# Layout of the semaphore declarations for the query and gate stages, and of the list of late constant loads

A Trainium2 kernel in raw Bass, reviewed for correctness before it was run.

## The reference

~~~python
import numpy as np
import jax
import jax.numpy as jnp
def _softmax(x, axis=-1):
    return jax.nn.softmax(x, axis=axis)
def _gelu(x):
    return jax.nn.gelu(x, approximate=True)
def _silu(x):
    return jax.nn.silu(x)
def _sigmoid(x):
    return jax.nn.sigmoid(x)
def _layernorm(x, axis=-1, eps=1e-05):
    m = jnp.mean(x, axis=axis, keepdims=True)
    v = jnp.var(x, axis=axis, keepdims=True)
    return (x - m) / jnp.sqrt(v + eps)
def _scatter_add(tgt, idx, src, axis=0):
    return tgt.at[idx].add(src)
def _segment_sum(src, seg, n):
    return jax.ops.segment_sum(src, seg, n)
kernel_name = 'mk_decoder_postln_d1_seqx_r2_f0848a'
def setup_inputs(seed: int=0):
    np.random.seed(seed)
    _w = jnp.asarray
    def _rec_inputs():
        import jax
        import jax.numpy as jnp
        _rk = jax.random.key(seed)
        x = -0.0003929 + 0.9999 * jax.random.normal(jax.random.fold_in(_rk, 1), (16, 256, 2048), jnp.float32)
        _lenS = 256 - jax.random.randint(jax.random.fold_in(_rk, 7), (16,), 0, max(1, 256 // 4) + 1, jnp.int32)
        _lenS2 = 256 - jax.random.randint(jax.random.fold_in(_rk, 8), (16,), 0, max(1, 256 // 4) + 1, jnp.int32)
        _ctx_4096P = jax.random.normal(jax.random.fold_in(_rk, 11), (16, 16, 2048), jnp.float32)
        _ctx_4096c = jax.random.dirichlet(jax.random.fold_in(_rk, 511), 0.3 * jnp.ones((16,), jnp.float32), (16, 256))
        _ctx_4096t = jnp.einsum('bsk,bkd->bsd', _ctx_4096c, _ctx_4096P)
        _ctx_4096t = _ctx_4096t * jax.lax.rsqrt(jnp.mean(jnp.square(_ctx_4096t)) + 1e-12) * 0.953939
        ctx_4096 = 2.81802e-05 + 1.00001 * (_ctx_4096t + 0.3 * jax.random.normal(jax.random.fold_in(_rk, 611), (16, 256, 2048), jnp.float32))
        return (x, ctx_4096)
    x, ctx_4096 = _rec_inputs()
    def _L0_attn_setup():
        import jax, jax.numpy as jnp
        import numpy as np
        HDC_DIM = 2048
        N_HEADS = 4
        HEAD_DIM = HDC_DIM // N_HEADS
        def _ste_sign(w):
            alpha = jnp.mean(jnp.abs(w), axis=-1, keepdims=True)
            hard = alpha * jnp.sign(w)
            hard = jnp.where(hard == 0, alpha, hard)
            return jax.lax.stop_gradient(hard - w) + w
        key = jax.random.key(seed)
        kx, kq, kk, kv = jax.random.split(key, 4)
        B, T = (4, 1024)
        x = jax.random.normal(kx, (B, T, HDC_DIM), dtype=jnp.float32)
        bv_q = jax.random.normal(kq, (N_HEADS, HEAD_DIM), dtype=jnp.float32) * 0.02
        bv_k = jax.random.normal(kk, (N_HEADS, HEAD_DIM), dtype=jnp.float32) * 0.02
        bv_v = jax.random.normal(kv, (N_HEADS, HEAD_DIM), dtype=jnp.float32) * 0.02
        return {'x': x, 'bv_q': bv_q, 'bv_k': bv_k, 'bv_v': bv_v}
    _L0_attn_all = _L0_attn_setup()
    _L0_attn_in = {k: v for k, v in _L0_attn_all.items() if k in ('bv_q', 'bv_k', 'bv_v')}
    del _L0_attn_all
    def _L0_xattn_setup():
        import jax, jax.numpy as jnp
        import numpy as np
        DIM = 256
        HEADS = 8
        DIM_HEAD = 64
        HIDDEN = HEADS * DIM_HEAD
        SCALE = DIM_HEAD ** (-0.5)
        key = jax.random.key(seed)
        ks = jax.random.split(key, 9)
        b, n = (8, 2048)
        std = 1.0 / np.sqrt(DIM)
        return {'q': jax.random.normal(ks[0], (b, DIM, n), jnp.float32), 'k': jax.random.normal(ks[1], (b, DIM, n), jnp.float32), 'v': jax.random.normal(ks[2], (b, DIM, n), jnp.float32), 'Wq': jax.random.normal(ks[3], (HIDDEN, DIM), jnp.float32) * std, 'Wk': jax.random.normal(ks[4], (HIDDEN, DIM), jnp.float32) * std, 'Wv': jax.random.normal(ks[5], (HIDDEN, DIM), jnp.float32) * std, 'Wo': jax.random.normal(ks[6], (DIM, HIDDEN), jnp.float32) * (1.0 / np.sqrt(HIDDEN)), 'bo': jax.random.normal(ks[7], (DIM,), jnp.float32) * 0.01, 'g': jnp.ones((1, DIM, 1), jnp.float32)}
    _L0_xattn_all = _L0_xattn_setup()
    _L0_xattn_in = {k: v for k, v in _L0_xattn_all.items() if k in ('Wq', 'Wk', 'Wv', 'Wo', 'bo', 'g')}
    del _L0_xattn_all
    def _L0_ffn_setup():
        import jax, jax.numpy as jnp
        import numpy as np
        LORA_SCALE = 16.0 / jnp.sqrt(16.0)
        TOP_K = 2
        key = jax.random.key(seed)
        k1, k2, k3, k4 = jax.random.split(key, 4)
        B_, S, D, O, E, R = (4, 1024, 2048, 2048, 4, 16)
        x = jax.random.normal(k1, (B_, S, D), dtype=jnp.float32)
        router_w = jax.random.normal(k2, (E, D), dtype=jnp.float32) * 0.02
        A = jax.random.normal(k3, (E, R, D), dtype=jnp.float32) * 0.02
        B = jax.random.normal(k4, (O,), dtype=jnp.float32)
        B = jax.random.normal(k4, (E, O, R), dtype=jnp.float32) * 0.02
        return {'x': x, 'router_w': router_w, 'A': A, 'B': B}
    _L0_ffn_all = _L0_ffn_setup()
    _L0_ffn_in = {k: v for k, v in _L0_ffn_all.items() if k in ('router_w', 'A', 'B')}
    del _L0_ffn_all
    return {'x': x, 'ctx_4096': ctx_4096, 'L0_attn_bv_q': _L0_attn_in['bv_q'], 'L0_attn_bv_k': _L0_attn_in['bv_k'], 'L0_attn_bv_v': _L0_attn_in['bv_v'], 'L0_xattn_Wq': _L0_xattn_in['Wq'], 'L0_xattn_Wk': _L0_xattn_in['Wk'], 'L0_xattn_Wv': _L0_xattn_in['Wv'], 'L0_xattn_Wo': _L0_xattn_in['Wo'], 'L0_xattn_bo': _L0_xattn_in['bo'], 'L0_xattn_g': _L0_xattn_in['g'], 'L0_ffn_router_w': _L0_ffn_in['router_w'], 'L0_ffn_A': _L0_ffn_in['A'], 'L0_ffn_B': _L0_ffn_in['B']}
def reference(x, ctx_4096, L0_attn_bv_q, L0_attn_bv_k, L0_attn_bv_v, L0_xattn_Wq, L0_xattn_Wk, L0_xattn_Wv, L0_xattn_Wo, L0_xattn_bo, L0_xattn_g, L0_ffn_router_w, L0_ffn_A, L0_ffn_B):
    import jax
    import jax.numpy as jnp
    def _L0_attn_ref(x, bv_q, bv_k, bv_v):
        import jax, jax.numpy as jnp
        import numpy as np
        HDC_DIM = 2048
        N_HEADS = 4
        HEAD_DIM = HDC_DIM // N_HEADS
        def _ste_sign(w):
            alpha = jnp.mean(jnp.abs(w), axis=-1, keepdims=True)
            hard = alpha * jnp.sign(w)
            hard = jnp.where(hard == 0, alpha, hard)
            return jax.lax.stop_gradient(hard - w) + w
        B, T, D = x.shape
        H, HD = (N_HEADS, HEAD_DIM)
        scale = HD ** (-0.5)
        q_bind = _ste_sign(bv_q)
        k_bind = _ste_sign(bv_k)
        v_bind = _ste_sign(bv_v)
        xh = x.reshape(B, T, H, HD)
        Q = xh * q_bind
        K = xh * k_bind
        V = xh * v_bind
        scores = jnp.einsum('bthd,bshd->bhts', Q, K) * scale
        causal = jnp.tril(jnp.ones((T, T), dtype=bool))
        attn = jnp.where(causal, jax.nn.sigmoid(scores * 4.0), 0.0)
        out = jnp.einsum('bhts,bshd->bthd', attn, V)
        return out.reshape(B, T, D)
    def _L0_xattn_ref(q, k, v, Wq, Wk, Wv, Wo, bo, g):
        import jax, jax.numpy as jnp
        import numpy as np
        DIM = 256
        HEADS = 8
        DIM_HEAD = 64
        HIDDEN = HEADS * DIM_HEAD
        SCALE = DIM_HEAD ** (-0.5)
        b = q.shape[0]
        qh = jnp.einsum('bcn,oc->bon', q, Wq).reshape(b, HEADS, DIM_HEAD, -1)
        kh = jnp.einsum('bcn,oc->bon', k, Wk).reshape(b, HEADS, DIM_HEAD, -1)
        vh = jnp.einsum('bcn,oc->bon', v, Wv).reshape(b, HEADS, DIM_HEAD, -1)
        qh = jax.nn.softmax(qh, axis=-2) * SCALE
        kh = jax.nn.softmax(kh, axis=-1)
        context = jnp.einsum('bhdn,bhen->bhde', kh, vh)
        out = jnp.einsum('bhde,bhdn->bhen', context, qh)
        out = out.reshape(b, HIDDEN, -1)
        out = jnp.einsum('bcn,oc->bon', out, Wo) + bo[None, :, None]
        norm = jnp.maximum(jnp.sqrt(jnp.sum(out * out, axis=1, keepdims=True)), 1e-12)
        return out / norm * g * np.sqrt(DIM)
    def _L0_ffn_ref(x, router_w, A, B):
        import jax, jax.numpy as jnp
        import numpy as np
        LORA_SCALE = 16.0 / jnp.sqrt(16.0)
        TOP_K = 2
        D = x.shape[-1]
        flat = x.reshape(-1, D)
        logits = flat @ router_w.T
        topk_vals, topk_idx = jax.lax.top_k(logits, TOP_K)
        sparse = jnp.full_like(logits, -jnp.inf)
        rows = jnp.arange(logits.shape[0])[:, None]
        sparse = sparse.at[rows, topk_idx].set(topk_vals)
        gates = jax.nn.softmax(sparse, axis=-1)
        mid = jnp.einsum('tf,erf->ter', flat, A)
        all_deltas = jnp.einsum('ter,eor->teo', mid, B) * LORA_SCALE
        delta = jnp.einsum('te,teo->to', gates, all_deltas)
        return delta.reshape(*x.shape[:-1], -1)
    x = _layernorm(x + _L0_attn_ref(x, L0_attn_bv_q, L0_attn_bv_k, L0_attn_bv_v), axis=-1)
    x = _layernorm(x + _L0_xattn_ref(x, ctx_4096, ctx_4096, L0_xattn_Wq, L0_xattn_Wk, L0_xattn_Wv, L0_xattn_Wo, L0_xattn_bo, L0_xattn_g), axis=-1)
    x = _layernorm(x + _L0_ffn_ref(x, L0_ffn_router_w, L0_ffn_A, L0_ffn_B), axis=-1)
    return x
_drawn_inputs = setup_inputs
def setup_inputs(seed=0):
    import zlib
    import numpy as np
    out = dict(_drawn_inputs(seed))
    spreads = {'L0_xattn_g': (1.0, 0.2)}
    factors = {'L0_attn_bv_q': 64.0, 'L0_attn_bv_k': 64.0}
    for name, (base, spread) in spreads.items():
        noise = np.random.default_rng([zlib.crc32(name.encode()), seed]).standard_normal(out[name].shape)
        drawn = base * np.exp(spread * noise) if base else spread * noise
        out[name] = jnp.asarray(drawn.astype(out[name].dtype))
    for name, factor in factors.items():
        out[name] = (out[name] * factor).astype(out[name].dtype)
    return out
~~~

## The kernel before

This version passed the check below.

Parts that the change does not touch are left out, as marked.

~~~python
from contextlib import ExitStack
import numpy as np
import concourse.bass as bass
from concourse import mybir
F32 = mybir.dt.float32
F32R = mybir.dt.float32r
ACT = mybir.ActivationFunctionType
ALU = mybir.AluOpType
AX = mybir.AxisListType
P = 128
B, T, D = 16, 256, 2048
H, HD = 4, 512
CT_, NT_, DT_ = T // P, D // P, HD // P
HID, LH, LD = 512, 8, 64
OT_ = HID // P
E, R, ER = 4, 16, 64
TOP_K = 2
KEY_ORDER = [range(4)] * 3 + [(0, 2, 3, 1)]
AH = 4
ARW = ER + E
CH = 4
LN_EPS = 1e-5
LORA_SCALE = 16.0 / 16.0 ** 0.5
HI, LO = 0, 1
def bank_of(stage, n, m=0):
    return {"qk": 4, "av": 6 + m, "k": m, "g": 5, "mt": 4 if n < 3 else 7,
            "et": m % 2 if n < 2 else (5, 1, 6, 7)[m] if n == 2 else 6 + m % 2,
            "q": n % 3, "qt": 3 + n % 2, "y": 5 + 2 * (n % 2), "yt": 6,
            "x2t": 6 + n % 2, "mid": 5, "midt": 3, "gated": 2, "delta": (6, 7, 5, 4)[n % 4]}[stage]
def products(ffn, rest):
    def heads(s, n, k):
        return [(s, n, m) for m in range(k)]
    ffn_a = [("x2t", j, 0) for j in range(8)] + [("mid", 0, 0)] if ffn else []
    midt = [("midt", 0, 0)] if ffn else []
    ffn_b = [("gated", 0, 0)] if ffn else []
    ffn_c = [("delta", k, 0) for k in range(8)] if ffn else []
    if not rest:
        return ffn_a + midt + ffn_b + ffn_c
    deltas = [ffn_c[:CH], ffn_c[CH:]]
    def turned(s, *cs):
        return [("et", s, c) for c in cs]
    out = [("qk", 0, 0)] + heads("k", 0, 4) + heads("av", 0, 2) + ffn_a + turned(0, 0, 1) + [("qk", 1, 0)]
    out += midt + [("g", 0, 0)] + turned(0, 2, 3) + ffn_b + heads("k", 1, 4) + heads("mt", 0, 3) + deltas[0]
    out += heads("av", 1, 2) + turned(1, 0, 1) + [("qk", 2, 0), ("g", 1, 0)] + turned(1, 2, 3)
    out += heads("av", 2, 2) + [("qk", 3, 0)] + heads("k", 2, 4) + heads("mt", 1, 3) + deltas[1]
    out += heads("av", 3, 2) + turned(2, 0, 1) + heads("k", 3, 4) + [("g", 2, 0)] + turned(2, 2, 3)
    out += turned(3, 0, 1) + [("g", 3, 0)] + heads("mt", 2, 3) + turned(3, 2, 3) + heads("mt", 3, 3)
    for s in range(NT_):
        out += [("q", s, 0), ("qt", s, 0)]
    return out + [(s, p, 0) for p in range(NT_ // 2) for s in ("y", "yt")]
def uses(order):
    count, at = [0] * 8, {}
    for job in order:
        b = bank_of(*job)
        count[b] += 1
        at[job] = count[b]
    return count, at
FIRST, FIRST_AT = uses(products(False, True))
EACH, EACH_AT = uses(products(True, True))
_, END_AT = uses(products(True, False))
def use_number(i, stage, n=0, m=0):
    job = (stage, n, m)
    b = bank_of(*job)
    if isinstance(i, int) and i == 0:
        return FIRST_AT[job]
    if isinstance(i, int) and i == B:
        return FIRST[b] + (B - 1) * EACH[b] + END_AT[job]
    return i * EACH[b] + (FIRST[b] - EACH[b] + EACH_AT[job])
def use_before(i, stage, n=0, m=0):
    b = bank_of(stage, n, m)
    if isinstance(i, int) and i == 0:
        return None
    return i * EACH[b] + (FIRST[b] - 2 * EACH[b] + EACH_AT[(stage, n, m)])
def build(nc, x, xt, ctx, ctxt, bv_v, b_cols, wqt, wkt, wvt, wot, bo, g, art, bt, out):
    with ExitStack() as stack:
        def sb(name, shape, dt=F32):
            return stack.enter_context(nc.sbuf_tensor(name, shape, dt))
        def sem(name):
            return stack.enter_context(nc.semaphore(name))
        wq = sb("wq", [P, CT_, 2, HID], F32R)
        wk = sb("wk", [P, CT_, 2, HID], F32R)
        wv = sb("wv", [P, CT_, HID])
        wo = sb("wo", [P, OT_, T])
        ar = sb("ar", [P, NT_, 2, ARW], F32R)
        b2 = sb("b2", [P, D], F32R)
        vb = sb("vb", [P, D])
        dcol = sb("dcol", [P, NT_])
        bo8 = sb("bo8", [P, T])
        ident = sb("ident", [P, P])
        halfmask = sb("halfmask", [P, 3, P])
        pairmask = sb("pairmask", [P, P])
        before = sb("before", [P, E, E])
        minus_half = sb("minus_half", [P, 2])
        g16 = sb("g16", [P, CT_])
        alpha = sb("alpha", [P, 3, H])
        cols = sb("cols", [P, 3, NT_])
        cols_tmp = sb("cols_tmp", [P, 3, NT_])
        xa = sb("xa", [P, CT_, D])
        x2 = sb("x2", [P, CT_, D])
        raw = sb("raw", [P, 2, 1024])
        xt_part = sb("xt_part", [P, 2, 2, 2, T], F32R)
        xd_part = sb("xd_part", [P, 2, 2, 2, T], F32R)
        xn_part = sb("xn_part", [P, 2, CT_, HD], F32R)
        prob = sb("prob", [P, 3, P])
        prob_part = sb("prob_part", [P, 2, 3, P], F32R)
        c_part = sb("c_part", [P, 2, CT_, D], F32R)
        ct_part = sb("ct_part", [P, NT_, 2, T], F32R)
        e_buf = sb("e_buf", [P, D])
        t_part = sb("t_part", [P, 2, 2, 512], F32R)
        m_part = sb("m_part", [P, OT_, 2, T], F32R)
        xv = sb("xv", [P, CT_, HD])
        ybuf = sb("ybuf", [P, 4, T])
        gs = sb("gs", [P, T])
        gt = sb("gt", [P, CT_, P])
        cx = sb("cx", [P, P])
        midt = ybuf[:, 0, :]
        md = sb("md", [P, CT_, ARW])
        msum = ybuf[:, 3, :]
        gated = ybuf[:, 1, :].rearrange("p (t a e) -> p t a e", t=CT_, a=2)
        gated_part = m_part[:, OT_ - 1, :, :].rearrange("p s (t n) -> p s t n", t=CT_)
        kmax4 = sb("kmax4", [P, CH])
        knmax = sb("knmax", [P, 1])
        kden4 = sb("kden4", [P, CH])
        kden = sb("kden", [P, 1])
        krden = sb("krden", [P, 1])
        qmin = sb("qmin", [P, 2, LH])
        qden = sb("qden", [P, 2, LH])
        qrden = sb("qrden", [P, 2, LH])
        yss = sb("yss", [P, 2, 2])
        ln_gate = sb("ln_gate", [P, 1])
        yssm = sb("yssm", [P, 2])
        yr = sb("yr", [P, 2, 2])
        stats = sb("stats", [P, 3, CT_, CH, 6])
        mv = sb("mv", [P, 3, CT_, 2])
        ve = sb("ve", [P, 3, CT_])
        rstd = sb("rstd", [P, 3, CT_])
        nmr = sb("nmr", [P, 3, CT_])
        ggt = sb("ggt", [P, CT_, E, E])
        geq = sb("geq", [P, CT_, E, E])
        grank = sb("grank", [P, CT_, E])
        gmax = sb("gmax", [P, CT_])
        gdif = sb("gdif", [P, CT_, E])
        gexp = sb("gexp", [P, CT_, E])
        gsum = sb("gsum", [P, CT_])
        ps = [stack.enter_context(nc.psum_tensor(f"bank{b}", [P, 512], F32)) for b in range(8)]
        def bank(stage, n=0, m=0):
            return ps[bank_of(stage, n, m)]
        bank_full = [sem(f"bank_full{b}") for b in range(8)]
        bank_free = [sem(f"bank_free{b}") for b in range(8)]
        def full(i, stage, n=0, m=0):
            return bank_full[bank_of(stage, n, m)], use_number(i, stage, n, m)
        def freed(i, stage, n=0, m=0):
            return bank_free[bank_of(stage, n, m)], use_number(i, stage, n, m)
        cols_loaded = sem("cols_loaded")
        wk_loaded, vb_loaded, late_loaded = sem("wk_loaded"), sem("vb_loaded"), sem("late_loaded")
        ident_made = sem("ident_made")
        pool_made = sem("pool_made")
        abs_made, abs_summed = sem("abs_made"), sem("abs_summed")
        setup_dve = sem("setup_dve")
        wk_ready, vb_ready, weights_ready = sem("wk_ready"), sem("vb_ready"), sem("weights_ready")
        raw_loaded = [sem(f"raw_loaded{k}") for k in range(2)]
        raw_used = sem("raw_used")
        x_loaded = [sem(f"x_loaded{k}") for k in range(CH)]
        stored = sem("stored")
        xt_hi, xt_d, xt_lo = sem("xt_hi"), sem("xt_d"), sem("xt_lo")
        qk_half = sem("qk_half")
        xn_hi, xn_lo = sem("xn_hi"), sem("xn_lo")
        prob_step, prob_ready = sem("prob_step"), sem("prob_ready")
        xt_dhi = sem("xt_dhi")
        c_hi, c_lo = sem("c_hi"), sem("c_lo")
        ct_hi, ct_lo = sem("ct_hi"), sem("ct_lo")
        kmax_step, kmax_ready = sem("kmax_step"), sem("kmax_ready")
        kden_step, krden_ready = sem("kden_step"), sem("krden_ready")
        et_hi, g_chunk = sem("et_hi"), sem("g_chunk")
        m_hi, m_lo = sem("m_hi"), sem("m_lo")
        ln_stats = [sem(f"ln_stats{k}") for k in range(3)]
        ln_var = [sem(f"ln_var{k}") for k in range(3)]
        ln_rstd = [sem(f"ln_rstd{k}") for k in range(3)]
        ln_nmr = [sem(f"ln_nmr{k}") for k in range(3)]
        ln_done = [sem(f"ln_done{k}") for k in range(3)]
        x1_hi, x1_lo, xv_made = sem("x1_hi"), sem("x1_lo"), sem("xv_made")
        q_min, q_sub, q_exp, q_sum, q_rden, q_norm = sem("q_min"), sem("q_sub"), sem("q_exp"), sem("q_sum"), sem("q_rden"), sem("q_norm")
        qt_hi = sem("qt_hi")
        y_made, y_square, y_guard, y_r = sem("y_made"), sem("y_square"), sem("y_guard"), sem("y_r")
        x2t_hi, mid_used = sem("x2t_hi"), sem("mid_used")
        gate_step, gate_diff, gate_exp, gated_ready = sem("gate_step"), sem("gate_diff"), sem("gate_exp"), sem("gated_ready")
        gated_hi, gate_norm = sem("gated_hi"), sem("gate_norm")
        gate_order = sem("gate_order")
        x2_normed, x3_begun = sem("x2_normed"), sem("x3_begun")
        RAW = [("xt", 0), ("c", 0), ("c", 1), ("c", 2), ("c", 3), ("xt", 1),
               ("ct", 0), ("ct", 1), ("ct", 2), ("ct", 3), ("xt", 2), ("xt", 3)]
        NRAW = len(RAW)
        def raw_slot(kind, k):
            return raw[:, RAW.index((kind, k)) % 2, :]
        def raw_arrived(i, kind, k):
            n = RAW.index((kind, k))
            return raw_loaded[n % 2], i * (16 * NRAW // 2) + 16 * (n // 2 + 1)
        w_staged = ybuf[:].rearrange("p a t -> p (a t)")
        ar_staged = x2[:, 0, 0:NT_ * ARW]
        block = stack.enter_context(nc.Block())
        def rounds(engine_type, first, heads, linear, rest):
            first()
            heads(0, False)
            with nc.Fori(1, B, engines=(engine_type,), hint_back_edge=True) as i:
                linear(i - 1, i)
                heads(i, True)
            linear(B - 1, None)
            rest(B)
        @block.sync
        def _(sp):
            sp.dma_start(cols[:].rearrange("p v n -> p (v n)"), b_cols).then_inc(cols_loaded, 16)
            def consts():
                sp.dma_start(w_staged, wkt).then_inc(wk_loaded, 16)
                sp.dma_start(vb[:], bv_v).then_inc(vb_loaded, 16)
            def late_consts():
                sp.wait_ge(wk_ready, 1)
                for dst, src in ((w_staged, wqt), (wv[:], wvt), (wo[:], wot), (ar_staged, art), (x2[:, 1, :], bt), (bo8[:], bo),
                                 (g16[:], g)):
                    sp.dma_start(dst, src).then_inc(late_loaded, 16)
            def load_raw(i, kind, k):
                n = RAW.index((kind, k))
                if not (isinstance(i, int) and i == 0 and n < 2):
                    sp.wait_ge(raw_used, i * NRAW + (n - 1))
                src = {"xt": xt, "c": ctx, "ct": ctxt}[kind]
                sp.dma_start(raw[:, n % 2, :], src[i, k]).then_inc(raw_loaded[n % 2], 16)
            def load_x(i, h):
                if not isinstance(i, int):
                    sp.wait_ge(bank_free[bank_of("yt", 2 * h + 1)], use_before(i, "yt", 2 * h + 1))
                sp.dma_start(xa[:, :, h * HD:(h + 1) * HD], x[i, h]).then_inc(x_loaded[h], 16)
            def ahead(i):
                load_raw(i, *RAW[0])
                load_raw(i, *RAW[1])
                if isinstance(i, int):
                    consts()
                load_raw(i, *RAW[2])
                load_x(i, 0)
                load_raw(i, *RAW[3])
                load_raw(i, *RAW[4])
                load_x(i, 1)
                load_raw(i, *RAW[5])
                load_x(i, 2)
                load_raw(i, *RAW[6])
                load_x(i, 3)
            def store(i):
                for t in range(CT_):
                    sp.wait_ge(ln_done[2], (i - 1) * CT_ + t + 1)
                    sp.dma_start(out[i - 1, t], x2[:, t, :]).then_inc(stored, 16)
            def heads(i, ffn):
                for n in range(7, NRAW):
                    load_raw(i, *RAW[n])
                if ffn:
                    store(i)
                else:
                    late_consts()
            rounds(mybir.EngineType.SP, lambda: ahead(0), heads,
                   lambda i, nxt: ahead(nxt) if nxt is not None else None, store)
            sp.wait_ge(stored, 16 * CT_ * B)
        @block.tensor
        def _(pe):
            mm = nc.tensor.matmul
            def free(i, stage, n=0, m=0):
                v = use_number(i, stage, n, m) - 1
                if not (isinstance(v, int) and v <= 0):
                    pe.wait_ge(bank_free[bank_of(stage, n, m)], v)
            def three(dst, stat, mov, first, last):
                mm(dst, stat(HI), mov(HI), start=first, stop=False)
                mm(dst, stat(HI), mov(LO), start=False, stop=False)
                return mm(dst, stat(LO), mov(HI), start=False, stop=last)
            def qk(i, h):
                free(i, "qk", h)
                dst = bank("qk", h)
                for half in range(2):
                    pe.wait_ge(xt_lo, i * 8 + 2 * h + half + 1)
                    pe.wait_ge(xt_d, i * 8 + 2 * h + half + 1)
                    for dt in range(2):
                        for s in range(CT_):
                            def stat(p):
                                return xt_part[:, half, p, dt, s * P:(s + 1) * P]
                            def mov(p):
                                return xd_part[:, half, p, dt, :]
                            o = dst[:, s * T:(s + 1) * T]
                            first = half == 0 and dt == 0 and s == 0
                            mm(o, stat(HI), mov(HI), start=first, stop=False, skip_group_check=True)
                            mm(o, stat(HI), mov(LO), start=False, stop=False, skip_group_check=True)
                            last = mm(o, stat(LO), mov(HI), start=False, stop=half == 1 and dt == 1,
                                      skip_group_check=True)
                    last.then_inc(qk_half if half == 0 else bank_full[bank_of("qk", h)], 1)
            def av(i, h):
                pe.wait_ge(prob_ready, i * H + h + 1)
                pe.wait_ge(xn_lo, (i * H + h) * 2 + 2)
                for t in range(CT_):
                    free(i, "av", h, t)
                    for s in range(t + 1):
                        last = three(bank("av", h, t)[:, :], lambda p: prob_part[:, p, s + t, :],
                                     lambda p: xn_part[:, p, s, :], s == 0, s == t)
                    last.then_inc(bank_full[bank_of("av", h, t)], 1)
            def kproj(i, h, between=()):
                for c in KEY_ORDER[h]:
                    if h == 0:
                        pe.wait_ge(c_lo, i * 2 * CH + 2 * c + 2)
                    free(i, "k", h, c)
                    for k in range(CT_):
                        last = three(bank("k", h, c)[:, :], lambda p: wk[:, k, p, h * P:(h + 1) * P],
                                     lambda p: c_part[:, p, k, c * 512:(c + 1) * 512], k == 0, k == CT_ - 1)
                    last.then_inc(bank_full[bank_of("k", h, c)], 1)
                    for at, what in between:
                        if at == c:
                            what()
            def keys_turned(i, h, c):
                pe.wait_ge(*freed(i, "k", h, c))
                free(i, "et", h, c)
                for n in range(4):
                    last = nc.tensor.transpose(bank("et", h, c)[:, n * P:(n + 1) * P],
                                               e_buf[:, (4 * c + n) * P:(4 * c + n + 1) * P], ident[:])
                last.then_inc(bank_full[bank_of("et", h, c)], 1)
            def context(i, h, c, turn=None):
                if h == 0:
                    pe.wait_ge(ct_lo, i * CH + c + 1)
                if c == 0:
                    free(i, "g", h)
                pe.wait_ge(*freed(i, "et", h, c))
                if turn is not None:
                    keys_turned(i, *turn)
                for n in range(4):
                    last = three(bank("g", h)[:, 0:T], lambda p: t_part[:, c % 2, p, n * P:(n + 1) * P],
                                 lambda p: ct_part[:, 4 * c + n, p, :], c == 0 and n == 0, c == 3 and n == 3)
                last.then_inc(g_chunk if c < 3 else bank_full[bank_of("g", h)], 1)
            def contexts(i, h):
                context(i, h, 0, (h, 2))
                context(i, h, 1, (h, 3))
                context(i, h, 2)
                context(i, h, 3)
            def mt(i, h, s):
                free(i, "mt", h, s)
                dst = bank("mt", h, s)
                if s == 0:
                    pe.wait_ge(*freed(i, "g", h))
                    for k in range(CT_):
                        last = nc.tensor.transpose(dst[:, k * P:(k + 1) * P], gs[:, k * P:(k + 1) * P], ident[:])
                elif s == 1:
                    for k in range(CT_):
                        last = mm(dst[:, 0:P], wv[:, k, h * P:(h + 1) * P], gt[:, k, :], start=k == 0,
                                  stop=k == CT_ - 1)
                else:
                    last = mm(dst[:, 0:T], cx[:], wo[:, h, :], start=True, stop=True)
                last.then_inc(bank_full[bank_of("mt", h, s)], 1)
            def x2_turned(i, j):
                pe.wait_ge(ln_done[1], (i - 1) * CH + j // 2 + 1)
                pe.wait_ge(x2_normed, (i - 1) * CH + j // 2 + 1)
                free(i, "x2t", j)
                for dt in range(2):
                    for t in range(CT_):
                        o = (dt * CT_ + t) * P
                        last = nc.tensor.transpose(bank("x2t", j)[:, o:o + P],
                                                   x2[:, t, (2 * j + dt) * P:(2 * j + dt + 1) * P], ident[:])
                last.then_inc(bank_full[bank_of("x2t", j)], 1)
            def x2_down(i):
                for j in range(8):
                    pe.wait_ge(*freed(i, "x2t", j))
                    if j < 6:
                        x2_turned(i, j + 2)
                    if j == 0:
                        free(i, "mid")
                    for dt in range(2):
                        last = three(bank("mid")[0:ARW, 0:T], lambda p: ar[:, 2 * j + dt, p, :],
                                     lambda p: t_part[:, j % 2, p, dt * T:(dt + 1) * T],
                                     j == 0 and dt == 0, j == 7 and dt == 1)
                    last.then_inc(mid_used if j < 7 else bank_full[bank_of("mid", 0)], 1)
            def mid_transpose(i):
                pe.wait_ge(*freed(i, "mid"))
                free(i, "midt")
                for t in range(CT_):
                    last = nc.tensor.transpose(bank("midt")[:, t * P:t * P + ARW], midt[0:ARW, t * P:(t + 1) * P],
                                               ident[0:ARW, 0:ARW])
                last.then_inc(bank_full[bank_of("midt", 0)], 1)
            def gated_transpose(i):
                pe.wait_ge(gated_ready, i * 4)
                free(i, "gated")
                for t in range(CT_):
                    last = nc.tensor.transpose(bank("gated")[:, t * P:(t + 1) * P],
                                               gated[:, t, :, :].rearrange("p a e -> p (a e)"), ident[:])
                last.then_inc(bank_full[bank_of("gated", 0)], 1)
            def delta(i, ks):
                for k in ks:
                    if k == 0:
                        pe.wait_ge(*freed(i, "gated"))
                    t, c = divmod(k, CH)
                    free(i, "delta", k)
# ... lines 389 to 400 left out
            def linear(i, nxt):
                for s in range(3, NT_ + 7):
# ... lines 403 to 409 left out
                    if 0 <= n < NT_:
                        pe.wait_ge(q_norm, i * NT_ + n + 1)
                        free(i, "qt", n)
                        for j in range(OT_):
# ... lines 414 to 512 left out
        def _(act):
# ... lines 514 to 528 left out
            def tanh(i, h):
                act.wait_ge(*full(i, "qk", h))
                if not (isinstance(i, int) and i == 0 and h == 0):
                    act.wait_ge(prob_ready, i * H + h)
                src = bank("qk", h)
                activation(prob[:, 0:2, :].rearrange("p a t -> p (a t)"), src[:, 0:T], ACT.Tanh,
                           scale=2.0 * HD ** -0.5)
                activation(prob[:, 2, :], src[:, T + P:2 * T], ACT.Tanh,
                           scale=2.0 * HD ** -0.5).then_inc(bank_free[bank_of("qk", h)], 1)
            def c_split_hi(i, c):
# ... lines 539 to 598 left out
            def gates_exp(i):
                act.wait_ge(gate_diff, i)
                activation(gexp[:], gdif[:], ACT.Exp).then_inc(gate_exp, 1)
            def gated_hi_part(i):
                act.wait_ge(*full(i, "gated"))
# ... lines 604 to 610 left out
            def x2_norm(i, c):
                if c == 0:
                    act.wait_ge(ln_nmr[1], i)
                cols = slice(c * 512, (c + 1) * 512)
                activation(x2[:, 1, cols], x2[:, 1, cols], ACT.Identity, bias=nmr[:, 1, 1:2],
                           scale=rstd[:, 1, 1:2]).then_inc(x2_normed, 1)
            def q_exps(i, s):
                act.wait_ge(q_sub, i * NT_ + s + 1)
                if s >= 4:
                    act.wait_ge(*full(i, "qt", s - 4))
# ... lines 621 to 629 left out
                rest = e_buf[:, o + AH * LD:o + 512]
                activation(rest, rest, ACT.Exp, scale=-1.0).then_inc(q_exp, 1)
            def linear(i, nxt):
                ahead = {4: lambda: xt_split_hi(nxt, 0), 6: lambda: c_split_hi(nxt, 0),
# ... lines 634 to 765 left out
        def _(pool):
# ... lines 767 to 839 left out
            def q_normed(i, n):
                pool.wait_ge(q_rden, i * NT_ + n + 1)
                v = e_buf[:, (n % 4) * 512:(n % 4 + 1) * 512].rearrange("p (h d) -> p h d", h=LH)
                tt(v, v, qrden[:, n % 2, :].unsqueeze(2).to_broadcast([P, LH, LD]),
                   ALU.mult).then_inc(q_norm, 1)
            def x3_norm(i, t):
                if t == 0:
                    pool.wait_ge(ln_nmr[2], i)
                    pool.sem_inc(x3_begun, 1)
                nc.gpsimd.tensor_scalar(x2[:, t, :], x2[:, t, :], rstd[:, 2, t:t + 1], nmr[:, 2, t:t + 1],
                                        ALU.mult, ALU.add).then_inc(ln_done[2], 1)
            def linear(i, nxt):
# ... lines 852 to 907 left out
        def _(dve):
            v = nc.vector
            done = [0]
            def link(ins):
                done[0] += 1
                ins.then_inc(setup_dve, 1)
                dve.wait_ge(setup_dve, done[0])
            def split(dst, src, k, sign=1.0):
                s3 = src.rearrange("p (k n) -> p k n", k=k)
                if sign != 1.0:
                    link(v.tensor_scalar(s3, s3, sign, None, ALU.mult))
                link(v.tensor_copy(dst[:, :, HI, :], s3))
                link(v.tensor_tensor(dst[:, :, LO, :], s3, dst[:, :, HI, :].bitcast(F32), ALU.subtract))
            def alpha_and_dcol():
                dve.wait_ge(abs_summed, 1)
# ... lines 923 to 945 left out
            def wk_split():
                dve.wait_ge(wk_loaded, 16)
                split(wk, w_staged, CT_, -1.0)
                dve.sem_inc(wk_ready, 1)
            def late_split():
                dve.wait_ge(late_loaded, 16 * 7)
                split(wq, w_staged, CT_, -1.0)
                split(ar, ar_staged, NT_)
                link(v.tensor_copy(b2[:], x2[:, 1, :]))
                link(v.tensor_tensor(b2[ER:P, :], x2[ER:P, 1, :], b2[ER:P, :].bitcast(F32), ALU.subtract))
                link(v.tensor_scalar(bo8[:], bo8[:], 1.0 / LH, None, ALU.mult))
                link(v.tensor_scalar(g16[:], g16[:], float(T) ** 0.5, None, ALU.mult))
                dve.sem_inc(weights_ready, 1)
            def xt_split_d(i, h, halves=range(2)):
                dve.wait_ge(*raw_arrived(i, "xt", h))
                for half in halves:
# ... lines 962 to 968 left out
                    for dt in range(2):
                        src = raw_slot("xt", h)[:, half * 512 + dt * T:half * 512 + (dt + 1) * T]
                        col = h * DT_ + half * 2 + dt
                        v.tensor_scalar(xd_part[:, half, HI, dt, :], src, dcol[:, col:col + 1], None,
                                        ALU.mult).then_inc(xt_dhi, 1)
                    for dt in range(2):
                        src = raw_slot("xt", h)[:, half * 512 + dt * T:half * 512 + (dt + 1) * T]
                        col = h * DT_ + half * 2 + dt
                        dve.wait_ge(xt_dhi, i * 16 + (2 * h + half) * 2 + dt + 1)
                        last = v.scalar_tensor_tensor(xd_part[:, half, LO, dt, :], src, dcol[:, col:col + 1],
                                                      xd_part[:, half, HI, dt, :].bitcast(F32), ALU.mult,
                                                      ALU.subtract)
# ... lines 981 to 1021 left out
            def m_add(i, h):
                dve.wait_ge(*full(i, "mt", h, 2))
                v.tensor_tensor(msum, bank("mt", h, 2)[:, 0:T], bo8[:],
                                ALU.add).then_inc(bank_free[bank_of("mt", h)], 1)
            def m_lo_part(i, h):
# ... lines 1027 to 1055 left out
            def gates(i):
                r = i - 1
                n = [0]
                def step(ins):
                    n[0] += 1
                    ins.then_inc(gate_step, 1)
                    dve.wait_ge(gate_step, r * 8 + n[0])
                dve.wait_ge(*freed(i, "midt"))
                logits = md[:, :, ER:ARW]
                step(v.tensor_reduce(gmax[:], logits, AX.X, ALU.max))
                v.tensor_tensor(gdif[:], logits, gmax[:].unsqueeze(2).to_broadcast([P, CT_, E]),
                                ALU.subtract).then_inc(gate_diff, 1)
                other = logits.unsqueeze(2).to_broadcast([P, CT_, E, E])
                own = logits.unsqueeze(3).to_broadcast([P, CT_, E, E])
# ... lines 1070 to 1075 left out
                step(v.tensor_reduce(grank[:], ggt[:], AX.X, ALU.add))
                dve.wait_ge(gate_exp, i)
                step(v.scalar_tensor_tensor(gexp[:], grank[:], TOP_K - 0.5, gexp[:], ALU.is_lt, ALU.mult))
                step(v.tensor_reduce(gsum[:], gexp[:], AX.X, ALU.add))
                step(v.reciprocal(gsum[:], gsum[:]))
                assert n[0] == 8
            def gate_mid(i):
# ... lines 1083 to 1086 left out
                for t in range(CT_):
                    for a in range(2):
                        v.scalar_tensor_tensor(gated[:, t, a, :].rearrange("p (e r) -> p e r", e=E),
                                               md[:, t, 0:ER].rearrange("p (e r) -> p e r", e=E), LORA_SCALE,
                                               gdif[:, t, :].unsqueeze(2).to_broadcast([P, E, R]),
                                               ALU.mult, ALU.mult).then_inc(gated_ready, 1)
            def gated_lo_part(i):
                dve.wait_ge(gated_hi, i)
# ... lines 1095 to 1097 left out
            def ffn_add(i, k):
                t, c = divmod(k, CH)
                cols = slice(c * 512, (c + 1) * 512)
                dve.wait_ge(*full(i, "delta", k))
                v.tensor_tensor(x2[:, t, cols], x2[:, t, cols], bank("delta", k)[:, :],
                                ALU.add).then_inc(bank_free[bank_of("delta", k)], 1)
            def ffn_stats(i, k):
                t, c = divmod(k, CH)
                dve.wait_ge(*freed(i, "delta", k))
                v.bn_stats(stats[:, 2, t, c, :], x2[:, t, c * 512:(c + 1) * 512]).then_inc(ln_stats[2], 1)
            def q_min_sub(i, s, between=None):
                dve.wait_ge(*full(i, "q", s))
                src = bank("q", s)[:, :].rearrange("p (h d) -> p h d", h=LH)
                v.tensor_reduce(qmin[:, s % 2, :], src, AX.X, ALU.min).then_inc(q_min, 1)
                if between is not None:
                    between()
                dve.wait_ge(q_min, i * NT_ + s + 1)
                if s >= 4:
                    dve.wait_ge(*full(i, "qt", s - 4))
                else:
                    dve.wait_ge(*full(i, "et", 3, s))
                v.tensor_tensor(e_buf[:, (s % 4) * 512 + AH * LD:(s % 4 + 1) * 512].rearrange(
                                    "p (h d) -> p h d", h=LH - AH), src[:, AH:LH, :],
                                qmin[:, s % 2, AH:LH].unsqueeze(2).to_broadcast([P, LH - AH, LD]),
                                ALU.subtract).then_inc(q_sub, 1)
            def q_sums(i, n):
                dve.wait_ge(q_exp, i * NT_ + n + 1)
                v.tensor_reduce(qden[:, n % 2, AH:LH],
                                e_buf[:, (n % 4) * 512 + AH * LD:(n % 4 + 1) * 512].rearrange(
                                    "p (h d) -> p h d", h=LH - AH), AX.X, ALU.add).then_inc(q_sum, 1)
            def q_factors(i, n):
                dve.wait_ge(q_sum, i * NT_ + n + 1)
                if n >= 2:
                    dve.wait_ge(q_norm, i * NT_ + n - 1)
                v.reciprocal(qrden[:, n % 2, :], qden[:, n % 2, :]).then_inc(q_rden, 1)
            def x2_norm(i, c):
                ln_apply(x2, 1, 0, slice(c * 512, (c + 1) * 512))
            def linear(i, nxt):
                ahead = {4: lambda: xt_split_d(nxt, 0)}
                for s in range(3, NT_ + 8):
# ... lines 1138 to 1168 left out
                    if a == 0 and 0 <= q < NT_ // 2:
                        cols = slice(q * T, (q + 1) * T)
                        dve.wait_ge(*full(i, "yt", q))
                        v.scalar_tensor_tensor(x2[:, 0, cols], bank("yt", q)[:, 0:T], g16[:, 0:1], xa[:, 0, cols],
                                               ALU.mult, ALU.add)
                        v.scalar_tensor_tensor(x2[:, 1, cols], bank("yt", q)[:, T:2 * T], g16[:, 1:2],
                                               xa[:, 1, cols], ALU.mult,
                                               ALU.add).then_inc(bank_free[bank_of("yt", q)], 1)
                    if a == 0 and 0 <= q < NT_ // 2 and q % 2 == 1:
                        c = q // 2
                        dve.wait_ge(*freed(i, "yt", q))
                        for t in range(CT_):
                            v.bn_stats(stats[:, 1, t, c, :], x2[:, t, c * 512:(c + 1) * 512]).then_inc(
                                ln_stats[1], 1)
                    if nxt is not None and s in ahead:
# ... lines 1184 to 1334 left out
def kernel(x, ctx_4096, L0_attn_bv_q, L0_attn_bv_k, L0_attn_bv_v, L0_xattn_Wq, L0_xattn_Wk, L0_xattn_Wv,
# ... lines 1336 to 1349 left out
    arrays = {
        "x": chunks(x), "xt": turned(x), "ctx": chunks(ctx_4096), "ctxt": turned(ctx_4096),
        "bv_v": rows(L0_attn_bv_v), "b_cols": np.concatenate(
            [np.asarray(b).reshape(NT_, P).T for b in (L0_attn_bv_q, L0_attn_bv_k, L0_attn_bv_v)], 1),
        "wqt": tiles(np.asarray(L0_xattn_Wq).T, CT_), "wkt": tiles(np.asarray(L0_xattn_Wk).T, CT_),
        "wvt": tiles(np.asarray(L0_xattn_Wv).T, CT_), "wot": tiles(np.asarray(L0_xattn_Wo).T, OT_),
        "bo": rows(L0_xattn_bo), "g": np.asarray(L0_xattn_g).reshape(CT_, P).T,
        "art": tiles(a_rows.T, NT_), "bt": np.concatenate([b_rows, b_rows], 0),
    }
    arrays = {f"in_{k}": np.ascontiguousarray(a) for k, a in arrays.items()}
    nc = bacc.Bacc("TRN2", target_bir_lowering=False, num_devices=1, dynamic_dma_scratch_size=1024)
    args = [nc.dram_tensor(k, a.shape, mybir.dt.from_np(a.dtype), kind="ExternalInput").ap()
            for k, a in arrays.items()]
    args.append(nc.dram_tensor("out", (B, CT_, P, D), F32, kind="ExternalOutput").ap())
# ... lines 1364 to 1367 left out
~~~

## The change

The change tidies the source so that long lines fit the line width. The query-stage and gate-stage semaphores are declared over two statements each. The list of seven late constant transfers in `late_consts` is wrapped at a different place. The instruction streams, the memory layout and the synchronisation are meant to stay as they were.

~~~diff
--- before.py
+++ after.py
@@ -178,13 +178,15 @@
         ln_rstd = [sem(f"ln_rstd{k}") for k in range(3)]
         ln_nmr = [sem(f"ln_nmr{k}") for k in range(3)]
         ln_done = [sem(f"ln_done{k}") for k in range(3)]
         x1_hi, x1_lo, xv_made = sem("x1_hi"), sem("x1_lo"), sem("xv_made")
-        q_min, q_sub, q_exp, q_sum, q_rden, q_norm = sem("q_min"), sem("q_sub"), sem("q_exp"), sem("q_sum"), sem("q_rden"), sem("q_norm")
+        q_min, q_sub, q_exp = sem("q_min"), sem("q_sub"), sem("q_exp")
+        q_sum, q_rden, q_norm = sem("q_sum"), sem("q_rden"), sem("q_norm")
         qt_hi = sem("qt_hi")
         y_made, y_square, y_guard, y_r = sem("y_made"), sem("y_square"), sem("y_guard"), sem("y_r")
         x2t_hi, mid_used = sem("x2t_hi"), sem("mid_used")
-        gate_step, gate_diff, gate_exp, gated_ready = sem("gate_step"), sem("gate_diff"), sem("gate_exp"), sem("gated_ready")
+        gate_step, gate_diff, gate_exp = sem("gate_step"), sem("gate_diff"), sem("gate_exp")
+        gated_ready = sem("gated_ready")
         gated_hi, gate_norm = sem("gated_hi"), sem("gate_norm")
         gate_order = sem("gate_order")
         x2_normed, x3_begun = sem("x2_normed"), sem("x3_begun")
         RAW = [("xt", 0), ("c", 0), ("c", 1), ("c", 2), ("c", 3), ("xt", 1),
@@ -213,10 +215,10 @@
                 sp.dma_start(w_staged, wkt).then_inc(wk_loaded, 16)
                 sp.dma_start(vb[:], bv_v).then_inc(vb_loaded, 16)
             def late_consts():
                 sp.wait_ge(wk_ready, 1)
-                for dst, src in ((w_staged, wqt), (wv[:], wvt), (wo[:], wot), (ar_staged, art), (x2[:, 1, :], bt), (bo8[:], bo),
-                                 (g16[:], g)):
+                for dst, src in ((w_staged, wqt), (wv[:], wvt), (wo[:], wot), (ar_staged, art), (x2[:, 1, :], bt),
+                                 (bo8[:], bo), (g16[:], g)):
                     sp.dma_start(dst, src).then_inc(late_loaded, 16)
             def load_raw(i, kind, k):
                 n = RAW.index((kind, k))
                 if not (isinstance(i, int) and i == 0 and n < 2):
~~~

## The check

The check is the build for the chip, then a run in the instruction-level simulator with its race detector on. The run must end, and the outputs must be finite and agree with the reference within bounds. The ways it can end:

A. it passes
B. a data race: two accesses to the same memory (SBUF, PSUM or DRAM) that nothing orders, a PSUM bank conflict among them
C. a semaphore race: a wait that different increments can meet, or an increment or clear that is not ordered with a wait and can change what the wait sees
D. deadlock or hang: instructions wait on each other for ever, whether the build finds the cycle, the simulator stops, or the run times out
E. NaN or inf turns up in an output or on the way
F. wrong values: finite, but they differ from the reference by more than the check allows
G. a read of memory that was never written or still holds another tile's data, or an access out of bounds
H. the build refuses the kernel: no space, an operand or instruction that the hardware rules do not allow, or a check of the builder such as low-precision accumulation
I. the chip stops the program with an error

## The review, before the run

The version before the change passed the same check. The question is therefore whether any edited line alters an instruction, an address, a semaphore identity or a count.

**Query semaphores.** The old line bound `q_min, q_sub, q_exp, q_sum, q_rden, q_norm` to six `sem(...)` calls in that order. The new lines bind `q_min, q_sub, q_exp` and then `q_sum, q_rden, q_norm`. Each name still receives the semaphore of its own string, so no two are swapped. A swap of `q_sub` and `q_exp`, for example, would have let `q_sums` read `e_buf` early. The right-hand sides exclude that.

**Gate semaphores.** The same holds for `gate_step, gate_diff, gate_exp` followed by `gated_ready = sem("gated_ready")`. This is a single name bound to a single call, with no trailing comma that would make it a tuple. `ins.then_inc(gate_step, 1)` and `pe.wait_ge(gated_ready, i * 4)` still receive semaphore objects.

**Allocation order.** Semaphores are entered on `stack` in call order, and that order is unchanged on both edited lines. The `qt_hi` line still follows `q_norm`, and `gated_hi` still follows `gated_ready`. Hardware indices are therefore the same. The declarations shown total 97, below the 256 a core has, and none is added or dropped.

**Late constants.** The tuple still lists `wqt, wvt, wot, art, bt, bo, g`, with the same destinations and in the same order. That is seven transfers of 16, or 112, and the Vector engine waits `16 * 7 = 112`. The seven share one semaphore, but only the full total is awaited, so an early partial count from one transfer cannot release the wait. The parentheses balance, and `(g16[:], g)` is still the last pair.

**Staging reuse.** `w_staged` is overwritten by `wqt` only after `sp.wait_ge(wk_ready, 1)`. `wk_split` posts that after every `link` of the split has been waited for. `ar_staged` takes 16 × 68 = 1088 of the 2048 columns of `x2[:, 0]`, and `bt` fills `x2[:, 1, :]`, so the two do not overlap. None of this moved.

**Counts near the renamed groups.**
- `gated_ready` receives 2 × 2 = 4 increments per round, against the wait `i * 4`.
- `gate_step` is asserted at 8 per round, matching `r * 8 + n[0]`.
- `q_min` rises once per `s`, against `i * NT_ + s + 1`.
- `raw_loaded[k]` takes six transfers of 16 per trip, or 96, matching `16 * NRAW // 2`.

**PSUM banks.** `bank_of`, `products` and the use-number tables are untouched, so bank order and the `bank_full`/`bank_free` values are the same for the first, looped and last rounds.

**Shapes, dtypes, numerics, SBUF space.** No tensor declaration, operand or arithmetic line changed. Uninitialised reads and tolerance are as in the passing version.

**Scope of names.** All new bindings sit at the same level of `build` as before, ahead of the engine blocks that close over them. Every one of the ten names is still bound before use, so no NameError can stop the build.

The place that deserves the least trust is the rewrapped tuple in `late_consts`. A lost or repeated pair there would break the 112 count or leave a weight unwritten. Compared pair by pair, it is identical.

Chances: A 98%, B 0.4%, C 0.3%, D 0.3%, E 0.1%, F 0.4%, G 0.2%, H 0.2%, I 0.1%.

Forecast: A.

## The result

The version passed the check.

## Which parts matter

Each of these was run through the same check:

- the change without its part at lines 182 to 182 (from `q_min, q_sub, q_exp, q_sum, q_rden, q_norm = sem("q_min"), sem("q_sub"`) of the kernel before: passed the check
- the change without its part at lines 186 to 186 (from `gate_step, gate_diff, gate_exp, gated_ready = sem("gate_step"), sem("g`) of the kernel before: passed the check
- the change without its part at lines 217 to 218 (from `for dst, src in ((w_staged, wqt), (wv[:], wvt), (wo[:], wot), (ar_stag`) of the kernel before: passed the check

## Why

The check passed, and it also passed with each of the three parts left out in turn. None of the parts is needed for the pass, and none of them spoils it. The printed lines explain this: the change moves a line break, splits two assignments in two, and leaves the recorded program as it was.

**Query and gate semaphores.** The old line makes six `sem(...)` calls in the order `q_min`, `q_sub`, `q_exp`, `q_sum`, `q_rden`, `q_norm`. The two new lines make the same six calls in the same order. The gate line is split the same way into `gate_step, gate_diff, gate_exp` and then `gated_ready = sem("gated_ready")`.

Python evaluates the right side from left to right, so `stack.enter_context(nc.semaphore(name))` runs in the old sequence. The declarations in `build` still number 97, below the 256 a core has.

Each increment and wait shown reaches its semaphore through the Python name. Binding a name to a semaphore with another label would therefore be harmless to the lines shown as long as each name kept a semaphore of its own. A harmful slip is sharing. Take `q_sub` and `q_exp` bound to one semaphore:
- The Vector engine's `.then_inc(q_sub, 1)` and the Scalar engine's `.then_inc(q_exp, 1)` would both raise it.
- The wait `dve.wait_ge(q_exp, i * NT_ + n + 1)` could then be met by subtractions instead of exponentials, and `q_sums` could read `e_buf` too early (not run).

A trailing comma after `sem("gated_ready")` would have made the name a tuple, and `pe.wait_ge(gated_ready, i * 4)` would no longer receive a semaphore (not run).

**Counts of the gate group.** `gate_mid` raises `gated_ready` 2 × 2 = 4 times per call, against the wait for `i * 4`. The `assert n[0] == 8` fixes the count of `gate_step` against `r * 8 + n[0]`. No line that counts was edited.

**Late constants.** The list still holds seven pairs in the same order with the same destinations. The line break falls inside the parentheses, so it has no meaning to Python. Each pair adds 16 through `.then_inc(late_loaded, 16)`, so the total is 112, and `late_split` waits for `16 * 7` = 112.
- One pair lost leaves the total at 96, so the Vector engine would wait at `late_split` for ever (not run).
- One pair repeated raises the total to 128, so 112 could be reached while a transfer is still in flight, and the split could read unfinished data (not run).
- A change of order alone would not matter to this wait, because it asks for the whole sum.

**Staging memory.** `sp.wait_ge(wk_ready, 1)` stays ahead of the loop. `wk_split` raises `wk_ready` only after each `link` has waited for its instruction, so `wqt` overwrites `w_staged` after its last read there. `ar_staged` takes 16 × 68 = 1088 columns of `x2[:, 0]` and `bt` fills `x2[:, 1, :]`, so the two do not overlap.

**What is not settled.** All the runs passed, so they show no slip at work; the failures above come from reading. The left-out lines are the same in both versions, but their own ordering rests on the passing runs and not on print.

## On a chip

The printed code gives the same semaphores, transfers and instructions before and after, so this change adds no question for a chip; what the earlier version left open stays open. The place to compare with the skill is `late_loaded`, which seven transfers share. "DMA: Bandwidth & Descriptors" in the Trainium skill says a partial count does not tell which bytes have landed, and `late_split` waits for the whole 112; no chip run is shown.

## The review in hindsight

The forecast was right. The deciding step was the pair-by-pair comparison: "The tuple still lists `wqt, wvt, wot, art, bt, bo, g`, with the same destinations and in the same order", together with 7 × 16 = 112 against `16 * 7`. The check that each name still has its own `sem(...)` call, in the old order, closed the other two parts, and the count of 97 declarations is correct.

One sentence is wrong: "A swap of `q_sub` and `q_exp`, for example, would have let `q_sums` read `e_buf` early." If the two names had merely exchanged semaphores, every `then_inc` and `wait_ge` shown would still meet on the same object through its name, and only labels and allocation places would differ. The danger in such a line is two names sharing one semaphore, or a name that is no longer a semaphore. The error did not affect the forecast, since the review also found that each name keeps its own call.

## What to carry to other kernels

When a change rewraps declarations, compare the names, the calls and their order one by one, and check that no two names share a semaphore and that no stray comma makes a tuple. An exchange of labels is harmless where every use goes through the name; two names on one semaphore can let a wait be met by the wrong increments. When a rewrapped list drives transfers on one semaphore, compare the entries pair by pair as well, since one lost and one repeated leave the sum unchanged, and compare the sum with the wait: here seven times 16 against 112.
